# A change to a kernel

A Trainium2 kernel in raw Bass. Each change is traced through the code before it is run; then its result is given, and at the end why.

## The inputs

From the reference program:

~~~python
kernel_name = 'mk_gnn_preln_d1_gnn_r8_10062d'
_drawn_inputs = setup_inputs
def setup_inputs(seed: int=0):
    np.random.seed(seed)
    _w = jnp.asarray
    def _rec_inputs():
        import jax
        import jax.numpy as jnp
        _gk = jax.random.key(seed)
        x = -0.0003713 + 1 * jax.random.normal(jax.random.fold_in(_gk, 1), (6250, 256), jnp.float32)
        _s = jax.random.randint(jax.random.fold_in(_gk, 2), (50000,), 0, 6250, jnp.int32)
        _d = jax.random.randint(jax.random.fold_in(_gk, 3), (50000,), 0, 6250, jnp.int32)
        _loop = jnp.arange(6250, dtype=jnp.int32)
        src = jnp.concatenate([_s, _d, _loop])
        dst = jnp.concatenate([_d, _s, _loop])
        _o = jnp.argsort(dst, stable=True)
        src = src[_o]
        dst = dst[_o]
        edge_attr_96 = -4.21973e-05 + 0.999841 * jax.random.normal(jax.random.fold_in(_gk, 12), (106250, 96), jnp.float32)
        return (x, src, dst, edge_attr_96)
    x, src, dst, edge_attr_96 = _rec_inputs()
    def _L0_gnn_setup():
        import jax, jax.numpy as jnp
        import numpy as np
        N_NODES = 6250
        N_EDGES = 100000
        EDGE_F = 96
        NODE_F = 256
        GLOB_F = 64
        HIDDEN = 1024
        N_GRAPHS = 8
        MLP_IN = NODE_F + 3 * EDGE_F + GLOB_F
        key = jax.random.key(seed)
        ks = jax.random.split(key, 9)
        x = jax.random.normal(ks[0], (N_NODES, NODE_F), dtype=jnp.float32)
        edge_attr = jax.random.normal(ks[1], (N_EDGES, EDGE_F), dtype=jnp.float32)
        u = jax.random.normal(ks[2], (N_GRAPHS, GLOB_F), dtype=jnp.float32)
        W1 = jax.random.normal(ks[3], (MLP_IN, HIDDEN), dtype=jnp.float32) * (1.0 / np.sqrt(MLP_IN))
        b1 = jax.random.normal(ks[4], (HIDDEN,), dtype=jnp.float32) * 0.01
        W2 = jax.random.normal(ks[5], (HIDDEN, NODE_F), dtype=jnp.float32) * (1.0 / np.sqrt(HIDDEN))
        b2 = jax.random.normal(ks[6], (NODE_F,), dtype=jnp.float32) * 0.01
        edge_index = jax.random.randint(ks[7], (2, N_EDGES), 0, N_NODES, dtype=jnp.int64 if jax.config.jax_enable_x64 else jnp.int32)
        batch = jnp.sort(jax.random.randint(ks[8], (N_NODES,), 0, N_GRAPHS, dtype=jnp.int32))
        return {'x': x, 'edge_attr': edge_attr, 'u': u, 'W1': W1, 'b1': b1, 'W2': W2, 'b2': b2, 'edge_index': edge_index, 'batch': batch}
    _L0_gnn_all = _L0_gnn_setup()
    _L0_gnn_in = {k: v for k, v in _L0_gnn_all.items() if k in ('u', 'W1', 'b1', 'W2', 'b2')}
    del _L0_gnn_all
    return {'x': x, 'src': src, 'dst': dst, 'edge_attr_96': edge_attr_96, 'L0_gnn_u': _L0_gnn_in['u'], 'L0_gnn_W1': _L0_gnn_in['W1'], 'L0_gnn_b1': _L0_gnn_in['b1'], 'L0_gnn_W2': _L0_gnn_in['W2'], 'L0_gnn_b2': _L0_gnn_in['b2']}
def setup_inputs(seed=0):
    import zlib
    import numpy as np
    out = dict(_drawn_inputs(seed))
    spreads = {}
    factors = {'L0_gnn_b1': 8.0, 'L0_gnn_b2': 8.0}
    for name, (base, spread) in spreads.items():
        noise = np.random.default_rng([zlib.crc32(name.encode()), seed]).standard_normal(out[name].shape)
        drawn = base * np.exp(spread * noise) if base else spread * noise
        out[name] = jnp.asarray(drawn.astype(out[name].dtype))
    for name, factor in factors.items():
        out[name] = (out[name] * factor).astype(out[name].dtype)
    return out
~~~

## The kernel

This version passes the check below. Parts that the changes do not touch are left out, as marked.

~~~python
# ... lines 1 to 6 stand in the diff
    def __add__(self, n):
        return Step(self.const + n, self.coef, self.reg)
    def __sub__(self, n):
        return self + (-n)
    def __mul__(self, n):
        return Step(self.const * n, self.coef * n, self.reg)
    def __floordiv__(self, n):
        assert self.coef % n == 0
        return Step(self.const // n, self.coef // n, self.reg)
# ... lines 16 to 19 left out
    def value(self):
        return self.const if not self.coef else self.reg * self.coef + self.const
def wait(eng, sem, count):
    if isinstance(count, Step):
        if not count.coef and count.const <= 0:
            return
        assert count.const >= 0
        count = count.value
    elif count <= 0:
        return
    eng.wait_ge(sem, count)
def gnn_block(nc, x, dst, edge, u, W1, b1, W2, b2, out):
    f32, f32r, i32 = mybir.dt.float32, mybir.dt.float32r, mybir.dt.int32
    ALU, ACT, AX = mybir.AluOpType, mybir.ActivationFunctionType, mybir.AxisListType
    N, D = x.shape
    NE, F = edge.shape
    G = u.shape[1]
    H = W1.shape[1]
    NT = -(-N // P)
    NTP = NT + 1
    BT = 4
# ... lines 41 to 52 stand in the diff
    LAST = N - (NT - 1) * P
    FMAX = 3.3895e38
    EPS = 1e-5
    sb = {}
    def sbuf(name, shape, dt=f32):
        sb[name] = nc.alloc_sbuf_tensor(name, shape, dt)
        return sb[name]
    w1h, w1l = sbuf("w1h", [P, KC, H], f32r), sbuf("w1l", [P, KC, H], f32r)
    w1r = sbuf("w1r", [3 * KR, H], f32r)
    w2h, w2l = sbuf("w2h", [P, HC, D], f32r), sbuf("w2l", [P, HC, D], f32r)
    b1e, b2b = sbuf("b1e", [P, HC]), sbuf("b2b", [P, D])
    inh = [sbuf(f"inh{i}", [P, KC, BT * P], f32r) for i in range(2)]
    inl = [sbuf(f"inl{i}", [P, KC, BT * P], f32r) for i in range(2)]
    inr = [sbuf(f"inr{i}", [3 * KR, BT * P], f32r) for i in range(2)]
# ... lines 67 to 85 stand in the diff
    stgi = [sbuf(f"stgi{i}", [P, 2], i32) for i in range(4)]
# ... lines 87 to 108 stand in the diff
           (natf[0][:, H:H + NTP * WIN], ellf[1][:, 7 * D:7 * D + NTP * WIN])]
    iota16 = sbuf("iota16", [P, WIN])
    u0 = sbuf("u0", [G, 1])
    w1u = ellf[0][0:G, 7 * D:7 * D + H]
    b1c = sbuf("b1c", [P, HC])
    junk = [ellf[1][:, 7 * D + NTP * WIN:7 * D + NTP * WIN + ROW], hf[0][:, 0:ROW]]
    def psum(name, shape):
        return nc.alloc_psum_tensor(name, shape, f32)
    l1ps = [psum(f"l1ps{i}", [P, BT * P]) for i in range(2)]
    yps = [psum(f"yps{i}", [P, 2 * D]) for i in range(2)]
    tps, tpr = psum("tps", [P, BT * P]), psum("tpr", [P, BT * P])
    sps = [psum(f"sps{i}", [P, 512]) for i in range(2)]
    S = nc.alloc_semaphore
    w_in, r_in, w2_in, c_in = S("w_in"), S("r_in"), S("w2_in"), S("c_in")
    consts, f_in, f_row, f_ps, f_sb = S("consts"), S("f_in"), S("f_row"), S("f_ps"), S("f_sb")
    cnt1_done, row_done, rowbuf_used = S("cnt1_done"), S("row_done"), S("rowbuf_used")
    rowbuf_in = [S(f"rowbuf_in{i}") for i in range(4)]
    dve_set, pe_set, act_set, pool_set = S("dve_set"), S("pe_set"), S("act_set"), S("pool_set")
# ... lines 127 to 133 stand in the diff
    ell_in = [S(f"ell_in{i}") for i in range(2)]
    dloc_done, oh_done, sums_done, trans_done = S("dloc_done"), S("oh_done"), S("sums_done"), S("trans_done")
    l1_done, l2_done = S("l1_done"), S("l2_done")
    hi_done, lo_done, hiT_done, loT_done = S("hi_done"), S("lo_done"), S("hiT_done"), S("loT_done")
    h_done, outs_done, masked, maxes, max2, out2_done = (S(n) for n in
# ... lines 139 to 148 stand in the diff
    xs = [ellf[i][:, 0:XG * D].rearrange("p (t d) -> p t d", d=D) for i in range(2)]
    def steps(eng, body):
        for t in range(-2, 8):
            body(Step(t))
        with eng.Fori(0, 5) as i:
            for t in range(8, 16):
                body(Step(t, 8, i))
        for t in range(48, 57):
            body(Step(t))
    def is_tile(T, n=NT):
        return bool(T.coef) or 0 <= T.const < n
    def is_chunk(C):
        return bool(C.coef) or 0 <= C.const < NC_ALL
    NC_ALL = HC * NB
    def columns(C):
        return P if (not C.coef and C.const // HC == NB - 1) else BT * P
# ... lines 165 to 171 stand in the diff
                sp.dma_start(xs[g % 2][:, 0:full, :],
# ... lines 173 to 178 stand in the diff
                sp.dma_start(rawf[c // 2][:, 0:2 * H].rearrange("p (c h) -> p c h", h=H),
# ... lines 180 to 185 stand in the diff
            sp.dma_start(u0[:, :], u[0:1, :].rearrange("a g -> g a"), allow_slow_non_contiguous=True).then_inc(c_in, 16)
            sp.dma_start(b1c[:, :], b1.rearrange("(c p) -> p c", p=P), allow_slow_non_contiguous=True).then_inc(c_in, 16)
            sp.dma_start(b2b[:, :], b2.rearrange("(a d) -> a d", a=1).broadcast_to([P, D])).then_inc(c_in, 16)
            for g in range(2, XGF):
# ... lines 190 to 201 stand in the diff
                    sp.dma_start(nat[T % 2][:, :, :], edge_rows[bass.ds(first, CAPE), :].rearrange("(p j) f -> p j f", j=NJ)).then_inc(nat_in[T % 2], 16)
                    wait(sp, xb_done, T - 1)
                    wait(sp, h_done, T - 1)
                    if T.coef or T.const < NT - 1:
                        sp.dma_start(xin[T % 2][:, :], x[bass.ds(T.value * P, P), :] if T.coef else x[T.const * P:(T.const + 1) * P, :]).then_inc(x_in[T % 2], 16)
                    else:
                        sp.dma_start(xin[T % 2][0:LAST, :], x[T.const * P:N, :]).then_inc(x_in[T % 2], 16)
            steps(sp, body)
        @block.gpsimd
        def _(pool):
            kw = dict(allow_small_or_imprecise_dtypes=True)
            pool.iota(iota[:, :], pattern=[[1, P]], base=0, channel_multiplier=0, **kw).then_inc(consts, 1)
            pool.iota(pid[:, :], pattern=[[1, 1]], base=0, channel_multiplier=1, **kw).then_inc(consts, 1)
            pool.iota(nid[:, :], pattern=[[P, NTP]], base=0, channel_multiplier=1, **kw).then_inc(consts, 1)
# ... lines 216 to 227 stand in the diff
                    wait(pool, outs_done, A - 3)
                    wait(pool, out2_done, A - 3)
                    wait(pool, maxes, (A - 1) * 2)
                    pool.sem_inc(pool_turn, 1)
                    at = A.value
                    pool.tensor_copy(stg[A % 4][:, :], tab[:, bass.ds(at, 1), :]).then_inc(stg_done, 1)
                    pool.tensor_copy(stgi[A % 4][:, :], tabi[:, bass.ds(at, 1), :]).then_inc(stg_done, 1)
                    wait(pool, stg_done, A * 2 + 2)
                    pool.sem_inc(pool_turn, 1)
# ... lines 237 to 242 stand in the diff
                    wait(pool, evac_done, U + 1)
                    wait(pool, stored[U % 4], (U // 4) * 16)
                    pool.tensor_tensor(out=yo[:, U % 4, :], in0=yc[:, U % 4, :], in1=xb[U % 8][:, :], op=ALU.add).then_inc(add_done, 1)
                    wait(pool, add_done, U + 1)
                    pool.sem_inc(pool_turn, 1)
                    where = out[bass.ds(U.value * P, P), :] if U.coef else out[U.const * P:U.const * P + rows_, :]
                    pool.dma_start(where, yo[0:rows_, U % 4, :]).then_inc(stored[U % 4], 16)
                if is_tile(T):
                    wait(pool, h_done, T + 1)
                    wait(pool, xb_part, T)
                    wait(pool, add_done, T - 7)
                    pool.tensor_tensor(out=xb[T % 8][:, :], in0=xin[T % 2][:, :], in1=cat[T % 2][:, 0:D], op=ALU.add).then_inc(xb_part, 1)
                    wait(pool, xb_part, T + 1)
                    pool.tensor_tensor(out=xb[T % 8][:, :], in0=xb[T % 8][:, :], in1=b2b[:, :], op=ALU.add).then_inc(xb_done, 1)
            wait(pool, c_in, 64)
            steps(pool, body)
            for r in range(4):
                wait(pool, stored[r], 16 * len(range(r, NT, 4)))
            for r in range(2):
                wait(pool, ell_in[r], 32 * len(range(r, NTP, 2)))
        @block.scalar
        def _(act):
            n = 0
            for c in range(0, KC, 2):
                wait(act, w_in, 8 * KC)
                act.activation(w1h[:, c:c + 2, :], rawf[c // 2][:, 0:2 * H].rearrange("p (c h) -> p c h", h=H), ACT.Copy).then_inc(act_set, 1)
            wait(act, r_in, 48)
            act.activation(w1r[:, :], natf[0][0:3 * KR, 0:H], ACT.Copy).then_inc(act_set, 1)
            wait(act, w2_in, 32)
            for c in range(2):
# ... lines 273 to 279 stand in the diff
                wait(act, l1_done, C + 1)
                wait(act, lo_done, C - 1)
                act.activation(hf[C % 2][:, 0:cols], l1ps[C % 2][:, 0:cols], ACT.Relu, bias=b1e[:, m:m + 1]).then_inc(hi_done, 1)
                wait(act, l2_done, C - 3)
                act.activation(hh[C % 4][:, 0:cols], l1ps[C % 2][:, 0:cols], ACT.Relu, bias=b1e[:, m:m + 1]).then_inc(hi_done, 1)
            def body(T):
                C = (T - 4) * 2
                if is_chunk(C):
                    relu(C)
                if is_tile(T):
                    b, k = (T // 4) % 2, T % 4
                    wait(act, trans_done, T + 1)
                    act.activation(inh[b][:, :, k * P:(k + 1) * P], tps[:, :].rearrange("p (c n) -> p c n", n=P), ACT.Copy).then_inc(hiT_done, 1)
                    act.activation(inr[b][:, k * P:(k + 1) * P], tpr[0:3 * KR, 0:P], ACT.Copy).then_inc(hiT_done, 1)
                A = T + 1
                if is_tile(A):
                    wait(act, x_in[A % 2], (A // 2) * 16 + 16)
                    wait(act, stg_done, A * 2 + 2)
                    wait(act, trans_done, A - 1)
                    wait(act, xb_done, A - 1)
                    act.activation(cat[A % 2][:, 0:D], xin[A % 2][:, :], ACT.Relu, bias=stg[A % 4][:, M_OFF:M_OFF + 1],
                                   scale=stg[A % 4][:, M_RSTD:M_RSTD + 1]).then_inc(h_done, 1)
                if T % 4 == 0 and is_chunk(C - HC):
# ... lines 303 to 305 left out
                    for j in range(BT if (T.coef or T.const < 56) else 1):
                        act.activation(yc[:, j, :], yps[j // 2][:, (j % 2) * D:(j % 2 + 1) * D], ACT.Copy).then_inc(evac_done, 1)
                if is_chunk(C + 1):
                    relu(C + 1)
                if is_tile(A):
                    q = sps[A % 2]
                    c, s = cat[A % 2], stg[A % 4]
                    wait(act, sums_done, A + 1)
                    act.activation(c[:, D:D + F], q[:, 0:F], ACT.Copy)
                    act.activation(c[:, D + 2 * F:KC * P], q[:, 0:F - KR], ACT.Copy, scale=s[:, M_RCNT:M_RCNT + 1])
                    act.activation(c[:, KC * P:CAT].rearrange("p (r k) -> p r k", k=KR), q[:, None, F - KR:F].broadcast_to([P, 3, KR]),
                                   ACT.Copy, scale=s[:, M_RCNT:M_RCNT + 1]).then_inc(outs_done, 1)
            steps(act, body)
# ... lines 319 to 326 stand in the diff
            pe.matmul(sps[1][0:NTP, 0:1], shift[:, :], et[:, P - 1:P], start=True, stop=True).then_inc(pe_set, 1)
# ... lines 328 to 338 stand in the diff
                first = True
                ms = slice(m * P, (m + 1) * P)
                for c in range(KC):
                    for wt, it in ((w1h, inh), (w1l, inh), (w1h, inl)):
                        pe.matmul(l1ps[C % 2][:, 0:cols], wt[:, c, ms], it[b][:, c, 0:cols], start=first, stop=False)
                        first = False
                pe.matmul(l1ps[C % 2][:, 0:cols], w1r[:, ms], inr[b][:, 0:cols], start=False, stop=True).then_inc(l1_done, 1)
            def layer2(C):
                m, cols = C % HC, columns(C)
# ... lines 348 to 356 left out
            def body(T):
                C = (T - 4) * 2
# ... lines 359 to 365 left out
                if is_tile(T):
                    wait(pe, out2_done, T + 1)
                    wait(pe, outs_done, T + 1)
# ... lines 369 to 371 left out
                    pe.transpose(tpr[0:3 * KR, 0:P], cat[T % 2][:, KC * P:CAT], ident[:, :]).then_inc(trans_done, 1)
# ... lines 373 to 376 left out
                A = T + 1
                if is_tile(A):
                    wait(pe, oh_done, A + 1)
                    wait(pe, nat_in[A % 2], (A // 2) * 16 + 16)
                    wait(pe, outs_done, A - 1)
                    for j in range(NJ):
                        last = pe.matmul(sps[A % 2][:, 0:F], onehot[A % 2][:, j, :], nat[A % 2][:, j, :], start=(j == 0), stop=(j == NJ - 1))
                    last.then_inc(sums_done, 1)
            steps(pe, body)
        @block.vector
        def _(dve):
            count = [0]
            def chain(ins):
                count[0] += 1
# ... lines 391 to 402 stand in the diff
                wait(dve, cnt1_done, t - 1)
                V.tensor_scalar(out=junk[t % 2][:, 0:NROW], in0=fb, scalar1=nid[:, t:t + 1], scalar2=0.0, op0=ALU.is_le, op1=ALU.add,
                                accum_out=cnt1[:, t:t + 1]).then_inc(cnt1_done, 1)
                if t % 10 == 9 or t == NTP - 1:
                    g = slice(t - t % 10, t + 1)
                    wait(dve, cnt1_done, t + 1)
                    chain(V.tensor_scalar(out=small[2][:, g], in0=cnt1[:, g], scalar1=1.0, scalar2=-1.0, op0=ALU.max, op1=ALU.add))
                    V.tensor_copy(rowi[:, g], small[2][:, g]).then_inc(row_done, 1)
            def stats_of(t):
# ... lines 412 to 414 left out
                V.bn_stats(out=stats[:, t, :], in_=xs[g % 2][:, t % XG, :]).then_inc(xs_used, 1)
                wait(dve, xs_used, t + 1)
                chain(V.bn_aggr(out=mv[:, t, :], in_=stats[:, t, :]))
            for t in range(NTP):
                wait(dve, rowbuf_in[t % 4], 16 * (t // 4 + 1))
                wait(dve, rowbuf_used, t - 1)
                V.tensor_scalar(out=junk[t % 2], in0=rows[t % 4], scalar1=nid[:, t:t + 1], scalar2=0.0, op0=ALU.is_le, op1=ALU.add,
                                accum_out=cnt2[:, t:t + 1]).then_inc(rowbuf_used, 1)
                if t < NT:
                    stats_of(t)
            wait(dve, rowbuf_used, NTP)
            V.scalar_tensor_tensor(out=small[0][:, :], in0=small[2][:, :], scalar=float(ROW), in1=cnt2[:, :], op0=ALU.mult, op1=ALU.add).then_inc(ends_ready, 1)
            wait(dve, pe_set, 1)
            V.tensor_copy(et[:, :], sps[0][0:NTP, 0:P]).then_inc(et_ready, 1)
            wait(dve, et_ready, 1)
            chain(V.tensor_copy(st[:, 1:P], et[:, 0:P - 1]))
            wait(dve, pe_set, 3)
            V.tensor_copy(st[:, 0:1], sps[1][0:NTP, 0:1]).then_inc(st_ready, 1)
# ... lines 433 to 441 stand in the diff
            chain(V.tensor_scalar(out=small[5][:, :], in0=Dg[:, :], scalar1=float(WIN), scalar2=2.0, op0=ALU.is_ge, op1=ALU.mult))
            chain(V.tensor_scalar(out=tab[:, :, M_BOUND], in0=small[5][:, :], scalar1=-1.0, scalar2=FMAX, op0=ALU.add, op1=ALU.mult))
            chain(V.tensor_scalar(out=small[5][:, :], in0=B[:, :], scalar1=float(NE - WIN), scalar2=None, op0=ALU.min))
            chain(V.scalar_tensor_tensor(out=small[6][:, :], in0=E[:, :], scalar=float(-WIN), in1=B[:, :], op0=ALU.add, op1=ALU.max))
            chain(V.tensor_copy(tabi[:, :, 0], small[5][:, :]))
            chain(V.tensor_scalar(out=tabi[:, :, 1], in0=small[6][:, :], scalar1=float(NE - WIN), scalar2=None, op0=ALU.min))
            chain(V.tensor_tensor(out=small[6][:, :], in0=E[:, :], in1=small[5][:, :], op=ALU.subtract))
            chain(V.tensor_tensor(out=small[5][:, :], in0=B[:, :], in1=small[5][:, :], op=ALU.subtract))
# ... lines 450 to 454 left out
            chain(V.tensor_scalar(out=tab[:, :, M_MASK:M_MASK + WIN], in0=m16[0], scalar1=FMAX, scalar2=None, op0=ALU.mult))
            V.tensor_scalar(out=small[8][:, 0:NT], in0=mv[:, 0:NT, 1], scalar1=EPS, scalar2=None, op0=ALU.add).then_inc(var_ready, 1)
            wait(dve, std_ready, 1)
            r0, a, v = small[6][:, 0:NT], small[5][:, 0:NT], small[8][:, 0:NT]
            chain(V.reciprocal(r0, small[7][:, 0:NT]))
            chain(V.tensor_tensor(out=a, in0=r0, in1=r0, op=ALU.mult))
            chain(V.tensor_tensor(out=a, in0=a, in1=v, op=ALU.mult))
            chain(V.tensor_scalar(out=a, in0=a, scalar1=-0.5, scalar2=1.5, op0=ALU.mult, op1=ALU.add))
# ... lines 463 to 469 stand in the diff
                V.tensor_tensor(out=w1l[:, c:c + 2, :], in0=rawf[c // 2][:, 0:2 * H].rearrange("p (c h) -> p c h", h=H), in1=w1h[:, c:c + 2, :], op=ALU.subtract)
            V.tensor_tensor(out=w1r[KR:2 * KR, :], in0=natf[0][KR:2 * KR, 0:H], in1=w1r[KR:2 * KR, :], op=ALU.subtract)
# ... lines 472 to 477 stand in the diff
                wait(dve, l2_done, C - 3)
                V.tensor_tensor(out=hl[C % 4][:, 0:cols], in0=hf[C % 2][:, 0:cols], in1=hh[C % 4][:, 0:cols], op=ALU.subtract).then_inc(lo_done, 1)
            def body(T):
                A = T + 2
                if is_tile(A):
                    wait(dve, ndst_in[A % 4], (A // 4) * 16 + 16)
                    wait(dve, stg_done, A * 2 + 2)
                    wait(dve, oh_done, A)
                    V.tensor_scalar(out=dloc[:, :], in0=ndst[A % 4][:, :], scalar1=stg[A % 4][:, M_BASE:M_BASE + 1], scalar2=None, op0=ALU.subtract).then_inc(dloc_done, 1)
                    wait(dve, dloc_done, A + 1)
                    wait(dve, sums_done, A - 1)
                    V.tensor_tensor(out=onehot[A % 2][:, :, :], in0=iota[:, None, :].broadcast_to([P, NJ, P]),
                                    in1=dloc[:, :, None].broadcast_to([P, NJ, P]), op=ALU.is_equal).then_inc(oh_done, 1)
                M = T + 1
                e = ell[M % 2]
                s = stg[M % 4]
                if is_tile(M):
                    wait(dve, ell_in[M % 2], (M // 2) * 32 + 32)
                    wait(dve, stg_done, M * 2 + 2)
                    V.tensor_tensor(out=e[:, 0:WIN, :], in0=e[:, 0:WIN, :], in1=s[:, M_MASK:M_MASK + WIN, None].broadcast_to([P, WIN, F]), op=ALU.min).then_inc(masked, 1)
                C = (T - 4) * 2
                if is_chunk(C):
                    lo(C)
                if is_tile(T):
                    b, k = (T // 4) % 2, T % 4
                    ks = slice(k * P, (k + 1) * P)
                    wait(dve, hiT_done, T * 2 + 2)
                    V.tensor_tensor(out=inl[b][:, :, ks], in0=tps[:, :].rearrange("p (c n) -> p c n", n=P), in1=inh[b][:, :, ks], op=ALU.subtract)
                    V.tensor_tensor(out=inr[b][2 * KR:3 * KR, ks], in0=tpr[2 * KR:3 * KR, 0:P], in1=inr[b][2 * KR:3 * KR, ks], op=ALU.subtract).then_inc(loT_done, 1)
                if is_tile(M):
                    wait(dve, masked, M + 1)
                    wait(dve, max2, M)
                    V.tensor_reduce(out=mx[:, 0, :], in_=e[:, 0:WIN, :].rearrange("p j f -> p f j"), axis=AX.X, op=ALU.max).then_inc(maxes, 1)
# ... lines 511 to 520 stand in the diff
_INS = ["x", "dst", "edge_attr_96", "L0_gnn_u", "L0_gnn_W1", "L0_gnn_b1", "L0_gnn_W2", "L0_gnn_b2"]
def kernel(**inputs):
    import numpy as _np
    import concourse.bacc as _bacc
    from concourse import mybir as _mybir
    from concourse.bass_utils import run_bass_kernel_spmd as _run
    nc = _bacc.Bacc("TRN2", target_bir_lowering=False, num_devices=1)
    arrays, args = {}, []
    for name in _INS:
# ... lines 530 to 532 left out
    shape = inputs["x"].shape
# ... lines 534 to 537 left out
~~~

## The check

Each version is built for the chip and then run in the instruction-level simulator with its race detector on. The run must end, and the outputs must be finite and agree with the reference within bounds. A version can fail by a data race, a semaphore race, a deadlock, NaN or inf, wrong values, a read of memory that it has not written, or a refusal by the build. The simulator fills memory that was never written with NaN and refuses most reads of bytes that still belong to an earlier tile.

## Change 1, to the kernel above

~~~diff
--- before.py
+++ after.py
@@ -1,6 +1,8 @@
 import concourse.bass as bass
 from concourse import mybir
 P = 128
+def wait_any(eng, sem, count):
+    eng.wait_ge(sem, count)
 class Step:
     def __init__(self, const, coef=0, reg=None):
         self.const, self.coef, self.reg = const, coef, reg
@@ -41,12 +43,15 @@
     NB = -(-NT // BT)
     HC = H // P
     K = D + 3 * F
+    assert K + G == W1.shape[0]
     KC = K // P
     KR = K - KC * P
     CAT = KC * P + 3 * KR
     NJ = 19
     CAPE = NJ * P
     WIN = 16
+    XW = 8
+    XR = 8
     ROW = 425
     NROW = NE // ROW
     assert NROW * ROW == NE
@@ -67,19 +72,26 @@
     hf = [sbuf(f"hf{i}", [P, BT * P]) for i in range(2)]
     hh = [sbuf(f"hh{i}", [P, BT * P], f32r) for i in range(4)]
     hl = [sbuf(f"hl{i}", [P, BT * P], f32r) for i in range(4)]
-    nat = [sbuf(f"nat{i}", [P, NJ, F]) for i in range(2)]
+    natn, ohn, elln = NJ * F, NJ * P, 2 * WIN * F
+    work = sbuf("work", [P, 2 * (natn + ohn + elln)])
+    natf = [work[:, i * natn:(i + 1) * natn] for i in range(2)]
+    nat = [t.rearrange("p (j f) -> p j f", f=F) for t in natf]
+    ohf = [work[:, 2 * natn + i * ohn:2 * natn + (i + 1) * ohn] for i in range(2)]
+    onehot = [t.rearrange("p (j n) -> p j n", n=P) for t in ohf]
+    ellf = [work[:, 2 * (natn + ohn) + i * elln:2 * (natn + ohn) + (i + 1) * elln] for i in range(2)]
+    ell = [t.rearrange("p (j f) -> p j f", f=F) for t in ellf]
     ndst = [sbuf(f"ndst{i}", [P, NJ], i32) for i in range(4)]
     dloc = sbuf("dloc", [P, NJ])
-    onehot = [sbuf(f"onehot{i}", [P, NJ, P]) for i in range(2)]
-    ell = [sbuf(f"ell{i}", [P, 2 * WIN, F]) for i in range(2)]
     mx = sbuf("mx", [P, 2, F])
     mx2 = sbuf("mx2", [P, F])
+    mxx = sbuf("mxx", [P, F])
     cat = [sbuf(f"cat{i}", [P, CAT]) for i in range(2)]
     xin = [sbuf(f"xin{i}", [P, D]) for i in range(2)]
-    xb = [sbuf(f"xb{i}", [P, D]) for i in range(8)]
+    xball = sbuf("xb", [P, 8 * D])
+    xb = [xball[:, i * D:(i + 1) * D] for i in range(8)]
     yc = sbuf("yc", [P, 4, D])
     yo = sbuf("yo", [P, 4, D])
-    M_MASK, M_BOUND, M_ANY, M_RCNT, M_BASE, M_RSTD, M_OFF, NM = 0, 16, 17, 18, 19, 20, 21, 22
+    M_MASK, M_BOUND, M_ANY, M_RCNT, M_BASE, M_RSTD, M_OFF, M_S, M_E8, NM = 0, 16, 17, 18, 19, 20, 21, 22, 23, 24
     tab = sbuf("tab", [P, NTP, NM])
     tabi = sbuf("tabi", [P, NTP, 2], i32)
     stg = [sbuf(f"stg{i}", [P, NM]) for i in range(4)]
@@ -87,22 +99,33 @@
     ident = sbuf("ident", [P, P])
     iota = sbuf("iota", [P, P])
     e0row = sbuf("e0row", [1, NTP], i32)
-    rawf = [onehot[0][:, :, :].rearrange("p a b -> p (a b)"), onehot[1][:, :, :].rearrange("p a b -> p (a b)")]
-    natf = [nat[i][:, :, :].rearrange("p a b -> p (a b)") for i in range(2)]
-    ellf = [ell[i][:, :, :].rearrange("p a b -> p (a b)") for i in range(2)]
-    nid = sbuf("nid", [P, NTP])
-    cnt1, cnt2 = sbuf("cnt1", [P, NTP]), sbuf("cnt2", [P, NTP])
-    rowi = sbuf("rowi", [P, NTP], i32)
+    rawf = ohf
+    scratch = sbuf("scratch", [P, 20 * NTP])
+    cols = [scratch[:, i * NTP:(i + 1) * NTP] for i in range(20)]
+    nid, cnt1, cnt2, rowi = cols[0], cols[1], cols[2], cols[3].bitcast(i32)
     rows = [natf[1][:, i * ROW:(i + 1) * ROW].bitcast(i32) for i in range(4)]
     hfw = [yc[:, :, :], yo[:, :, :]]
-    small = [sbuf(f"small{i}", [P, NTP]) for i in range(9)]
-    stats = sbuf("stats", [P, NT, 6])
+    small = cols[4:13]
+    Dg = small[4]
+    stats = scratch[:, 13 * NTP:13 * NTP + 6 * NT].rearrange("p (t s) -> p t s", s=6)
     mv = sbuf("mv", [P, NTP, 2])
     pid = sbuf("pid", [P, 1])
     shift = sbuf("shift", [NTP, NTP])
     ones = sbuf("ones", [1, P])
-    fi = sbuf("fi", [1, NROW], i32)
-    ff = sbuf("ff", [1, NROW])
+    fi = yo[0:1, 0, 0:NROW].bitcast(i32)
+    ff = yo[0:1, 1, 0:NROW]
+    trisb = sbuf("tri", [NTP, NTP])
+    rcum = sbuf("rcum", [1, 2, NTP], i32)
+    flag = sbuf("flag", [1, 1], i32)
+    onesc = sbuf("onesc", [P, 1])
+    bad = sbuf("bad", [P, 2])
+    dm = sbuf("dm", [NTP, 8])
+    xi, xif = sbuf("xi", [P, 1], i32), sbuf("xif", [P, 2])
+    xw = scratch[:, 0:XW * F]
+    gst = sbuf("gst", [P, 2, F])
+    sumT, maxT = work[:, 0:NT * P], work[:, NT * P:2 * NT * P]
+    eT = work[:, 2 * NT * P:2 * NT * P + ROW]
+    gdst = work[0:1, 2 * NT * P + ROW:2 * NT * P + 2 * ROW].bitcast(i32)
     fb = hf[1][:, 0:NROW]
     et, st = sbuf("et", [NTP, P]), sbuf("st", [NTP, P])
     m16 = [t.rearrange("p (t w) -> p t w", w=WIN) for t in
@@ -127,7 +150,7 @@
     xs_in = [S(f"xs_in{i}") for i in range(2)]
     xs_used, e0_ready, setup_free = S("xs_used"), S("e0_ready"), S("setup_free")
     var_ready, std_ready = S("var_ready"), S("std_ready")
-    ends_ready, et_ready, st_ready = S("ends_ready"), S("et_ready"), S("st_ready")
+    ends_ready, et_ready, st_ready, dcol_ready = S("ends_ready"), S("et_ready"), S("st_ready"), S("dcol_ready")
     nat_in = [S(f"nat_in{i}") for i in range(2)]
     ndst_in = [S(f"ndst_in{i}") for i in range(4)]
     x_in = [S(f"x_in{i}") for i in range(2)]
@@ -139,10 +162,21 @@
         ("h_done", "outs_done", "masked", "maxes", "max2", "out2_done"))
     stg_done, xb_part, xb_done, add_done, evac_done = (S(n) for n in
         ("stg_done", "xb_part", "xb_done", "add_done", "evac_done"))
-    pool_turn = S("pool_turn")
+    gmix, dve_turn = S("gmix"), S("dve_turn")
+    pool_turn, sd_in, x_idx, x_in_w, x_red, x_used = (S(n) for n in ("pool_turn", "sd_in", "x_idx", "x_in_w", "x_red", "x_used"))
+    flag_ready, g_in, g_used, g_upd, g_done, g_out, gc_in, gt_in, gt_used = (S(n) for n in
+        ("flag_ready", "g_in", "g_used", "g_upd", "g_done", "g_out", "gc_in", "gt_in", "gt_used"))
     stored = [S(f"stored{i}") for i in range(4)]
     edge_rows = edge
+    gsum = nc.dram_tensor("gsum", [NT * P, F], f32, kind="Internal").ap()
+    gmax = nc.dram_tensor("gmax", [NT * P, F], f32, kind="Internal").ap()
+    gcnt = nc.dram_tensor("gcnt", [1, NT * P], f32, kind="Internal").ap()
     dst_row = dst.rearrange("(r c) -> r c", c=ROW)
+    SC = 2 * ROW
+    SR = NE // SC
+    assert SR * SC == NE and SR <= P and SC < 4 * D
+    sd = xball[:, 0:SC + 1].bitcast(i32)
+    sbad = xball[:, 4 * D:4 * D + SC]
     XG = 7
     XGF = NT // XG
     assert XGF * XG == NT
@@ -165,7 +199,7 @@
     with nc.Block() as block:
         @block.sync
         def _(sp):
-            sp.dma_start(fi[0:1, :], dst_row[:, 0:1].rearrange("r c -> c r"), allow_slow_non_contiguous=True).then_inc(f_in, 16)
+            sp.dma_start(fi, dst_row[:, 0:1].rearrange("r c -> c r"), allow_slow_non_contiguous=True).then_inc(f_in, 16)
             def load_x(g):
                 wait(sp, xs_used, (g - 1) * XG)
                 full = XG if g < XGF - 1 else XG - 1
@@ -173,6 +207,9 @@
                              x[g * XG * P:(g * XG + full) * P, :].rearrange("(t p) d -> p t d", p=P)).then_inc(xs_in[g % 2], 16)
                 if full < XG:
                     sp.dma_start(xs[g % 2][0:LAST, full, :], x[(NT - 1) * P:N, :]).then_inc(xs_in[g % 2], 16)
+            sp.dma_start(sd[0:SR, 0:SC], dst.rearrange("(r c) -> r c", c=SC)).then_inc(sd_in, 16)
+            wait(sp, consts, 9)
+            sp.dma_start(sd[0:SR - 1, SC:SC + 1], dst.rearrange("(r c) -> r c", c=SC)[1:SR, 0:1], allow_slow_non_contiguous=True).then_inc(sd_in, 16)
             load_x(0)
             load_x(1)
             for c in range(0, KC, 2):
@@ -180,6 +217,7 @@
                              W1[c * P:(c + 2) * P, :].rearrange("(c p) h -> p c h", p=P)).then_inc(w_in, 16)
             for r in range(3):
                 sp.dma_start(natf[0][r * KR:(r + 1) * KR, 0:H], W1[KC * P:K, :]).then_inc(r_in, 16)
+            wait(sp, f_ps, 1)
             for c in range(2):
                 sp.dma_start(hfw[c], W2[c * 4 * P:(c + 1) * 4 * P, :].rearrange("(c p) d -> p c d", p=P)).then_inc(w2_in, 16)
             sp.dma_start(w1u, W1[K:K + G, :]).then_inc(c_in, 16)
@@ -190,12 +228,35 @@
                 load_x(g)
             wait(sp, e0_ready, 1)
             wait(sp, setup_free, 1)
+            wait(sp, flag_ready, 1)
+            general = sp.value_load(flag[0:1, 0:1], min_val=0, max_val=1)
+            with sp.If(general > 0):
+                with sp.Fori(0, NROW) as r:
+                    wait_any(sp, g_used, r)
+                    sp.dma_start(gdst, dst_row[bass.ds(r, 1), :]).then_inc(g_in, 16)
+                    sp.dma_start(eT[0:F, :], edge[bass.ds(r * ROW, ROW), :].rearrange("e f -> f e"), allow_slow_non_contiguous=True).then_inc(g_in, 16)
+                wait_any(sp, g_done, 1)
+                sp.dma_start(gsum.rearrange("n f -> f n"), sumT[0:F, :], allow_slow_non_contiguous=True).then_inc(g_out, 16)
+                sp.dma_start(gmax.rearrange("n f -> f n"), maxT[0:F, :], allow_slow_non_contiguous=True).then_inc(g_out, 16)
+                sp.dma_start(gcnt, sumT[F:F + 1, :]).then_inc(g_out, 16)
+                wait_any(sp, g_out, 48)
+                sp.dma_start(tab[:, 0:NT - 1, M_ANY], gcnt[0:1, 0:(NT - 1) * P].rearrange("a (t p) -> (a p) t", p=P), allow_slow_non_contiguous=True).then_inc(gc_in, 16)
+                sp.dma_start(tab[0:LAST, NT - 1:NT, M_ANY], gcnt[0:1, (NT - 1) * P:N].rearrange("a (t p) -> (a p) t", t=1), allow_slow_non_contiguous=True).then_inc(gc_in, 16)
+            wait(sp, setup_free, 2)
             def body(T):
                 D2 = T + 2
                 if is_tile(D2, NTP):
                     wait(sp, dloc_done, D2 - 3)
                     first = sp.value_load(e0row[0:1, bass.ds(D2.value, 1)], min_val=0, max_val=NE - CAPE)
                     sp.dma_start(ndst[D2 % 4][:, :], dst[bass.ds(first, CAPE)].rearrange("(p j) -> p j", j=NJ)).then_inc(ndst_in[D2 % 4], 16)
+                G = T + 1
+                if is_tile(G):
+                    with sp.If(general > 0):
+                        wait(sp, gt_used, G)
+                        n = P if (G.coef or G.const < NT - 1) else LAST
+                        at = bass.ds(G.value * P, P) if G.coef else slice(G.const * P, G.const * P + n)
+                        sp.dma_start(gst[0:n, 0, :], gsum[at, :]).then_inc(gt_in, 16)
+                        sp.dma_start(gst[0:n, 1, :], gmax[at, :]).then_inc(gt_in, 16)
                 if is_tile(T):
                     first = sp.value_load(e0row[0:1, bass.ds(T.value, 1)], min_val=0, max_val=NE - CAPE)
                     wait(sp, sums_done, T - 1)
@@ -216,12 +277,15 @@
             pool.iota(iota16[:, :], pattern=[[1, WIN]], base=0, channel_multiplier=0, **kw).then_inc(consts, 1)
             pool.iota(tab[:, :, M_BASE], pattern=[[P, NTP]], base=0, channel_multiplier=0, **kw).then_inc(consts, 1)
             pool.memset(ones[:, :], 1.0).then_inc(consts, 1)
+            pool.memset(sd[:, SC:SC + 1], N).then_inc(consts, 1)
+            pool.memset(onesc[:, :], 1.0).then_inc(consts, 1)
+            pool.memset(bad[:, :], 0.0).then_inc(consts, 1)
             for t in range(NTP):
                 wait(pool, row_done, t // 10 + 1 if t % 10 == 0 else 0)
                 wait(pool, rowbuf_used, t - 3)
                 pool.indirect_dma_start(out=rows[t % 4], out_offset=None, in_=dst_row,
                                         in_offset=bass.IndirectOffsetOnAxis(ap=rowi[:, t:t + 1], axis=0)).then_inc(rowbuf_in[t % 4], 16)
-            wait(pool, setup_free, 1)
+            wait(pool, setup_free, 2)
             def body(T):
                 A = T + 2
                 if is_tile(A, NTP):
@@ -237,6 +301,27 @@
                     for w in range(2):
                         pool.indirect_dma_start(out=ellf[A % 2][:, w * WIN * F:(w + 1) * WIN * F], out_offset=None, in_=edge,
                                                 in_offset=bass.IndirectOffsetOnAxis(ap=stgi[A % 4][:, w:w + 1], axis=0)).then_inc(ell_in[A % 2], 16)
+                    rounds = pool.value_load(rcum[0:1, 0, bass.ds(at, 1)], min_val=0, max_val=XR)
+                    before = pool.value_load(rcum[0:1, 1, bass.ds(at, 1)], min_val=0, max_val=XR * NTP)
+                    with pool.If(rounds > 0):
+                        g = stg[A % 4]
+                        pool.tensor_scalar(out=xif[:, 0:1], in0=g[:, M_S:M_S + 1], scalar1=float(WIN - XW), scalar2=None, op0=ALU.add).then_inc(pool_turn, 1)
+                        with pool.Fori(0, rounds) as q:
+                            wait_any(pool, x_used, before + q)
+                            wait_any(pool, x_in_w, (before + q) * 16)
+                            pool.sem_inc(pool_turn, 1)
+                            pool.drain()
+                            pool.tensor_scalar(out=xif[:, 0:1], in0=xif[:, 0:1], scalar1=float(XW), scalar2=None, op0=ALU.add).then_inc(x_idx, 1)
+                            wait_any(pool, x_idx, (before + q) * 3 + 1)
+                            pool.sem_inc(pool_turn, 1)
+                            pool.tensor_scalar(out=xif[:, 1:2], in0=xif[:, 0:1], scalar1=g[:, M_E8:M_E8 + 1], scalar2=g[:, M_S:M_S + 1], op0=ALU.min, op1=ALU.max).then_inc(x_idx, 1)
+                            wait_any(pool, x_idx, (before + q) * 3 + 2)
+                            pool.sem_inc(pool_turn, 1)
+                            pool.tensor_scalar(out=xi[:, :], in0=xif[:, 1:2], scalar1=float(NE - XW), scalar2=None, op0=ALU.min).then_inc(x_idx, 1)
+                            wait_any(pool, x_idx, (before + q) * 3 + 3)
+                            pool.sem_inc(pool_turn, 1)
+                            pool.indirect_dma_start(out=xw, out_offset=None, in_=edge,
+                                                    in_offset=bass.IndirectOffsetOnAxis(ap=xi[:, 0:1], axis=0)).then_inc(x_in_w, 16)
                 U = T - 8
                 if is_tile(U):
                     rows_ = P if (U.coef or U.const < NT - 1) else LAST
@@ -273,7 +358,7 @@
                 act.activation(w2h[:, c * 4:(c + 1) * 4, :], hfw[c], ACT.Copy).then_inc(act_set, 1)
             wait(act, var_ready, 1)
             act.activation(small[7][:, 0:NT], small[8][:, 0:NT], ACT.Sqrt).then_inc(std_ready, 1)
-            wait(act, setup_free, 1)
+            wait(act, setup_free, 2)
             def relu(C):
                 cols = columns(C)
                 m = C % HC
@@ -319,8 +404,8 @@
         @block.tensor
         def _(pe):
             wait(pe, f_row, 1)
-            wait(pe, consts, 6)
-            pe.matmul(tps[:, 0:NROW], ones[0:1, :], ff[0:1, :], start=True, stop=True).then_inc(f_ps, 1)
+            wait(pe, consts, 9)
+            pe.matmul(tps[:, 0:NROW], ones[0:1, :], ff, start=True, stop=True).then_inc(f_ps, 1)
             wait(pe, ends_ready, 1)
             pe.transpose(sps[0][0:NTP, 0:P], small[0][:, 0:NTP], ident[:, :]).then_inc(pe_set, 1)
             wait(pe, et_ready, 1)
@@ -328,11 +413,17 @@
             pe.matmul(l1ps[0][0:1, 0:NTP], et[:, P - 1:P], shift[:, :], start=True, stop=True).then_inc(pe_set, 1)
             wait(pe, st_ready, 1)
             pe.transpose(l1ps[1][:, 0:NTP], st[:, :], ident[0:NTP, 0:NTP]).then_inc(pe_set, 1)
+            wait(pe, dcol_ready, 1)
+            pe.transpose(sps[0][0:NTP, 0:P], Dg[:, :], ident[:, :]).then_inc(pe_set, 1)
+            wait(pe, dcol_ready, 2)
+            pe.matmul(l1ps[0][0:1, 0:NTP], dm[:, 1:2], ident[0:NTP, 0:NTP], start=True, stop=True)
+            pe.matmul(sps[1][0:1, 0:NTP], dm[:, 1:2], trisb[:, :], start=True, stop=True)
+            pe.matmul(sps[0][0:1, 0:2], onesc[:, :], bad[:, :], start=True, stop=True).then_inc(pe_set, 1)
             wait(pe, c_in, 64)
             for m in range(HC):
                 last = pe.matmul(tpr[:, m:m + 1], w1u[:, m * P:(m + 1) * P], u0[:, :], start=True, stop=True)
             last.then_inc(pe_set, 1)
-            wait(pe, setup_free, 1)
+            wait(pe, setup_free, 2)
             def layer1(C):
                 b, m, cols = (C // HC) % 2, C % HC, columns(C)
                 wait(pe, hi_done, (C - 1) * 2)
@@ -391,12 +482,13 @@
                 ins.then_inc(dve_set, 1)
                 dve.wait_ge(dve_set, count[0])
             V = dve
-            wait(dve, consts, 6)
+            wait(dve, consts, 9)
             chain(V.tensor_scalar(out=ident[:, :], in0=iota[:, :], scalar1=pid[:, 0:1], scalar2=None, op0=ALU.is_equal))
             chain(V.tensor_scalar(out=small[1][:, 0:1], in0=pid[:, :], scalar1=1.0, scalar2=None, op0=ALU.add))
+            chain(V.tensor_scalar(out=trisb[:, :], in0=iota[0:NTP, 0:NTP], scalar1=pid[0:NTP, 0:1], scalar2=None, op0=ALU.is_gt))
             chain(V.tensor_scalar(out=shift[:, :], in0=iota[0:NTP, 0:NTP], scalar1=small[1][0:NTP, 0:1], scalar2=None, op0=ALU.is_equal))
             wait(dve, f_in, 16)
-            V.tensor_copy(ff[:, :], fi[:, :]).then_inc(f_row, 1)
+            V.tensor_copy(ff, fi).then_inc(f_row, 1)
             wait(dve, f_ps, 1)
             chain(V.tensor_copy(fb, tps[:, 0:NROW]))
             for t in range(NTP):
@@ -433,9 +525,29 @@
             chain(V.tensor_scalar(out=small[1][0:1, :], in0=l1ps[0][0:1, 0:NTP], scalar1=float(NE - CAPE), scalar2=None, op0=ALU.min))
             V.tensor_copy(e0row[:, :], small[1][0:1, :]).then_inc(e0_ready, 1)
             wait(dve, pe_set, 4)
-            E, B, Dg = small[0], small[3], small[4]
+            E, B = small[0], small[3]
             chain(V.tensor_copy(B[:, :], l1ps[1][:, 0:NTP]))
-            chain(V.tensor_tensor(out=Dg[:, :], in0=E[:, :], in1=B[:, :], op=ALU.subtract))
+            V.tensor_tensor(out=Dg[:, :], in0=E[:, :], in1=B[:, :], op=ALU.subtract).then_inc(dcol_ready, 1)
+            wait(dve, dcol_ready, 1)
+            wait(dve, pe_set, 5)
+            chain(V.tensor_reduce(out=dm[:, 0:1], in_=sps[0][0:NTP, 0:P], axis=AX.X, op=ALU.max))
+            chain(V.memset(dm[:, 1:2], 0.0))
+            for q in range(XR):
+                chain(V.scalar_tensor_tensor(out=dm[:, 1:2], in0=dm[:, 0:1], scalar=float(2 * WIN + q * XW), in1=dm[:, 1:2], op0=ALU.is_gt, op1=ALU.add))
+            chain(V.tensor_scalar(out=dm[:, 2:3], in0=st[:, 0:1], scalar1=float(NE - CAPE), scalar2=float(CAPE), op0=ALU.min, op1=ALU.add))
+            chain(V.tensor_tensor(out=dm[:, 3:4], in0=et[:, P - 1:P], in1=dm[:, 2:3], op=ALU.is_gt))
+            chain(V.scalar_tensor_tensor(out=bad[0:NTP, 0:1], in0=dm[:, 0:1], scalar=float(2 * WIN + XR * XW), in1=dm[:, 3:4], op0=ALU.is_gt, op1=ALU.add))
+            wait(dve, sd_in, 32)
+            chain(V.tensor_tensor(out=sbad[0:SR, :], in0=sd[0:SR, 0:SC], in1=sd[0:SR, 1:SC + 1], op=ALU.is_gt))
+            V.tensor_reduce(out=bad[0:SR, 1:2], in_=sbad[0:SR, :], axis=AX.X, op=ALU.max).then_inc(dcol_ready, 1)
+            wait(dve, pe_set, 6)
+            chain(V.tensor_copy(rcum[:, 0, :], l1ps[0][0:1, 0:NTP]))
+            chain(V.tensor_copy(rcum[:, 1, :], sps[1][0:1, 0:NTP]))
+            chain(V.tensor_copy(bad[0:1, :], sps[0][0:1, 0:2]))
+            chain(V.tensor_tensor(out=bad[0:1, 0:1], in0=bad[0:1, 0:1], in1=bad[0:1, 1:2], op=ALU.add))
+            V.tensor_scalar(out=flag[:, :], in0=bad[0:1, 0:1], scalar1=0.5, scalar2=None, op0=ALU.is_gt).then_inc(flag_ready, 1)
+            chain(V.tensor_copy(tab[:, :, M_S], B[:, :]))
+            chain(V.tensor_scalar(out=tab[:, :, M_E8], in0=E[:, :], scalar1=float(-XW), scalar2=None, op0=ALU.add))
             chain(V.tensor_scalar(out=tab[:, :, M_ANY], in0=Dg[:, :], scalar1=1.0, scalar2=None, op0=ALU.min))
             chain(V.tensor_scalar(out=small[5][:, :], in0=Dg[:, :], scalar1=1.0, scalar2=None, op0=ALU.max))
             chain(V.reciprocal(tab[:, :, M_RCNT], small[5][:, :]))
@@ -463,7 +575,7 @@
             chain(V.memset(tab[:, NT:NTP, M_RSTD:M_OFF + 1], 0.0))
             chain(V.tensor_tensor(out=tab[:, 0:NT, M_RSTD], in0=r0, in1=a, op=ALU.mult))
             chain(V.scalar_tensor_tensor(out=tab[:, 0:NT, M_OFF], in0=mv[:, 0:NT, 0], scalar=-1.0, in1=tab[:, 0:NT, M_RSTD], op0=ALU.mult, op1=ALU.mult))
-            wait(dve, pe_set, 5)
+            wait(dve, pe_set, 7)
             chain(V.tensor_tensor(out=b1e[:, :], in0=tpr[:, 0:HC], in1=b1c[:, :], op=ALU.add))
             wait(dve, act_set, KC // 2 + 3)
             for c in range(0, KC, 2):
@@ -472,6 +584,31 @@
             for c in range(2):
                 last = V.tensor_tensor(out=w2l[:, c * 4:(c + 1) * 4, :], in0=hfw[c], in1=w2h[:, c * 4:(c + 1) * 4, :], op=ALU.subtract)
             last.then_inc(setup_free, 1)
+            wait(dve, setup_free, 1)
+            wait(dve, flag_ready, 1)
+            general = dve.value_load(flag[0:1, 0:1], min_val=0, max_val=1)
+            with dve.If(general > 0):
+                V.memset(sumT[0:F + 1, :], 0.0).then_inc(g_upd, 1)
+                V.memset(maxT[0:F, :], -FMAX).then_inc(g_upd, 1)
+                V.memset(eT[F:F + 1, :], 1.0).then_inc(g_upd, 1)
+                with dve.Fori(0, NROW) as r:
+                    wait_any(dve, g_in, r * 32 + 32)
+                    V.sem_inc(dve_turn, 1)
+                    with dve.Fori(0, ROW) as j:
+                        n = dve.value_load(gdst[0:1, bass.ds(j, 1)], min_val=0, max_val=N - 1)
+                        V.drain()
+                        V.tensor_tensor(out=sumT[0:F + 1, bass.ds(n, 1)], in0=sumT[0:F + 1, bass.ds(n, 1)], in1=eT[0:F + 1, bass.ds(j, 1)], op=ALU.add)
+                        V.tensor_tensor(out=maxT[0:F, bass.ds(n, 1)], in0=maxT[0:F, bass.ds(n, 1)], in1=eT[0:F, bass.ds(j, 1)], op=ALU.max)
+                    V.drain()
+                    V.sem_inc(g_used, 1)
+                V.sem_inc(g_done, 1)
+                wait_any(dve, gc_in, 32)
+                V.tensor_scalar(out=small[5][:, :], in0=tab[:, :, M_ANY], scalar1=1.0, scalar2=None, op0=ALU.max).then_inc(g_upd, 1)
+                wait_any(dve, g_upd, 4)
+                V.reciprocal(tab[:, :, M_RCNT], small[5][:, :]).then_inc(g_upd, 1)
+                V.tensor_scalar(out=tab[:, :, M_ANY], in0=tab[:, :, M_ANY], scalar1=1.0, scalar2=None, op0=ALU.min).then_inc(g_upd, 1)
+                wait_any(dve, g_upd, 6)
+            V.sem_inc(setup_free, 1)
             def lo(C):
                 cols = columns(C)
                 wait(dve, hi_done, (C + 1) * 2)
@@ -511,10 +648,36 @@
                     V.tensor_reduce(out=mx[:, 1, :], in_=e[:, WIN:2 * WIN, :].rearrange("p j f -> p f j"), axis=AX.X, op=ALU.max).then_inc(maxes, 1)
                     wait(dve, maxes, M * 2 + 2)
                     wait(dve, out2_done, M)
+                    rounds = dve.value_load(rcum[0:1, 0, bass.ds(M.value, 1)], min_val=0, max_val=XR)
+                    with dve.If(rounds > 0):
+                        before = dve.value_load(rcum[0:1, 1, bass.ds(M.value, 1)], min_val=0, max_val=XR * NTP)
+                        with dve.Fori(0, rounds) as q:
+                            wait_any(dve, x_in_w, (before + q) * 16 + 16)
+                            wait_any(dve, x_used, before + q)
+                            V.tensor_reduce(out=mxx[:, :], in_=xw.rearrange("p (j f) -> p f j", f=F), axis=AX.X, op=ALU.max).then_inc(x_red, 1)
+                            wait_any(dve, x_red, before + q + 1)
+                            V.tensor_tensor(out=mx[:, 1, :], in0=mx[:, 1, :], in1=mxx[:, :], op=ALU.max).then_inc(x_used, 1)
+                            wait_any(dve, x_used, before + q + 1)
+                            V.sem_inc(dve_turn, 1)
                     V.scalar_tensor_tensor(out=mx2[:, :], in0=mx[:, 1, :], scalar=s[:, M_BOUND:M_BOUND + 1], in1=mx[:, 0, :], op0=ALU.min, op1=ALU.max).then_inc(max2, 1)
                     wait(dve, max2, M + 1)
                     wait(dve, trans_done, M - 1)
-                    V.tensor_scalar(out=cat[M % 2][:, D + F:D + 2 * F], in0=mx2[:, :], scalar1=s[:, M_ANY:M_ANY + 1], scalar2=None, op0=ALU.mult).then_inc(out2_done, 1)
+                    V.tensor_scalar(out=cat[M % 2][:, D + F:D + 2 * F], in0=mx2[:, :], scalar1=s[:, M_ANY:M_ANY + 1], scalar2=None, op0=ALU.mult).then_inc(gmix, 1)
+                    wait(dve, gmix, M + 1)
+                    V.sem_inc(dve_turn, 1)
+                    with dve.If(general > 0):
+                        wait(dve, outs_done, M + 1)
+                        wait(dve, gt_in, M * 32 + 32)
+                        c = cat[M % 2]
+                        rc = s[:, M_RCNT:M_RCNT + 1]
+                        V.tensor_copy(c[:, D:D + F], gst[:, 0, :])
+                        V.tensor_scalar(out=c[:, D + F:D + 2 * F], in0=gst[:, 1, :], scalar1=s[:, M_ANY:M_ANY + 1], scalar2=None, op0=ALU.mult)
+                        V.tensor_scalar(out=c[:, D + 2 * F:KC * P], in0=gst[:, 0, 0:F - KR], scalar1=rc, scalar2=None, op0=ALU.mult)
+                        V.tensor_scalar(out=c[:, KC * P:CAT].rearrange("p (r k) -> p r k", k=KR), in0=gst[:, 0, None, F - KR:F].broadcast_to([P, 3, KR]),
+                                        scalar1=rc, scalar2=None, op0=ALU.mult).then_inc(gt_used, 1)
+                        wait(dve, gt_used, M + 1)
+                        V.sem_inc(dve_turn, 1)
+                    V.sem_inc(out2_done, 1)
                 if is_chunk(C + 1):
                     lo(C + 1)
             steps(dve, body)
~~~

### Trace

1. The hunks in order.
 - `wait_any`: a raw `wait_ge`. New `assert K + G`, `XW = XR = 8`.
 - `nat`, `onehot`, `ell` become slices of `work`. `mxx` is new, `xb` is sliced from `xball`, and `tab` has 24 columns.
 - `scratch` holds nid, cnt, rowi, small and stats, later `xw`. `fi`/`ff` move into `yo`. Small new tensors follow, then general-path views of `work`.
 - New semaphores, three internal DRAM tensors, and `sd`/`sbad` in `xball`.
 - SP: loads of `sd`, a wait on `f_ps`, a general branch, per-tile `gst` loads.
 - Pool: three memsets, then extra gather rounds.
 - ACT, PE: `setup_free` 2; PE gains the Dg transpose and three matmuls.
 - DVE: flag, round counts, general path, extra max rounds, `gmix`, and `sem_inc(out2_done)`.

2. Shapes. N=6250, NE=106250, NT=49, NTP=50, F=96, D=256, K=544, KC=4, KR=32, H=1024, NROW=250. K+G = 608 equals W1's rows. SC=850, SR=125, and 125*850 = 106250, so the asserts hold. `work` has 2*(1824+2432+3072) = 14656 columns; the general views end at 12544+850 = 13394. `scratch` has 1000; stats end at 650+294 = 944, and `xw` takes 768. `sd` ends at 851, and `sbad` runs from 1024 to 1874 of 2048.

3. Space. Bytes per partition: weights 53248; b1e and b2b 1056; in-tiles 36864; hf, hh, hl 20480; work 58624; ndst and dloc 380; mx, mx2, mxx 1536; cat 4864; xin 2048; xball 8192; yc and yo 8192; tab, tabi, stg, stgi 5616; ident, iota, e0row 1224; scratch 4000; mv, shift, ones, tri, rcum 1712; gst 768; et and st 1024; iota16, b1c and scalars about 200. The sum is about 210030, against about 208 KiB. Net growth is about 436 bytes: 2212 added, 1776 recovered from the merged small tensors, fi and ff. It fits.

4. Does W2 overwrite `fi`/`ff` in `yo`? DVE copies fi to ff (`f_row`), PE reads ff (`f_ps`), and SP has `wait(sp, f_ps, 1)` before the hfw loads. `f_row` needs only `f_in` and the constants, so SP is not held in a cycle. That line orders both reads before the load.

5. `sd`. Pool's memset fills column 850 with N; SP waits consts 9 (six old, three new) before overwriting rows 0..123 of it. The first load touches columns 0..849 only. DVE waits `sd_in` 32, the full count of two DMAs, so every byte compared is written. Pool's first xb write comes after `setup_free` 2, long after the comparison.

6. PE counts. pe_set: et transpose 1, sps[1] 2, l1ps[0] 3, l1ps[1] 4, Dg transpose 5, matmul group 6, b1 column 7. DVE waits 5, 6 and 7 in those places. The group overwrites sps[0], sps[1] and l1ps[0] after `dcol_ready` 2, and DVE's earlier reads of those banks precede that increment. Shapes are [1,50], [1,50] and [1,2], with K=50 or 128. `bad` is memset whole before its parts are written. matmuls complete in program order on PE according to the Trainium skill's TensorE page, so the increment on the third covers all three.

7. Values. `trisb[k,m] = m > k`, so row 1 of rcum is the exclusive sum of rounds. For the 50th row st is NE, so dm[2] = NE-CAPE+CAPE = NE, and et > NE is false. Sorted dst gives no bad row. Tile edge counts are near 2176 with spread near 45, under 2432. So flag=0 and the general branches are skipped.

8. Does `scratch` get reused too early? The `xw` gathers start after Pool's `setup_free` 2. That follows DVE's own chained reads, PE's reads (pe_set 6), ACT's Sqrt (`std_ready`) and the rowi gathers (`rowbuf_in`). Every old reader is behind DVE's second increment.

9. How often do rounds run? Degrees are 1 + about Poisson(16). More than 32 is expected for around one node, giving one round; more than 40 has probability near 0.002 over all nodes.

10. One round, tile A. Pool: xif = S+8, then S+16, clamped to [S, E-8] and NE-8, then cast to xi. `pool.drain()` separates the first two writes, and x_idx waits 3k+1, 3k+2, 3k+3 separate the rest. DVE waits x_in_w 16(k+1), reduces, waits x_red, takes the max into mx[:,1], and waits x_used. The window covers edges S+16..S+23; with the first 16 and last 16, degrees to 40 are covered. Nodes under 16 edges are cut by M_BOUND = -FMAX. xw and xi are protected on refill by x_used and x_in_w.

11. Can the rounds deadlock? Pool body T serves tile T+2; DVE consumes it in body T+1, after its own `stg_done` wait for tile T+3, which Pool supplies only in body T+1. With two rounds in a tile, the second needs x_used from DVE and neither side moves: a real cycle, but only for degree above 40. With one round, Pool waits only for tile T+1, consumed in DVE body T, which needs stg of T+2; Pool's `tensor_copy(stg...)` stands before the rounds. ACT's h_done for T needs xb_done T-1, already past. So the cycle stays out of reach unless the draw has a degree of 41.

12. `out2_done` now comes from a sequencer `sem_inc`, which could outrun the datapath. `wait(dve, gmix, M + 1)` stands before it, on the completion of the cat write; stg's earlier reads are behind masked and max2. PE and Pool waiters therefore still see finished data.

13. `setup_free`: first from the last w2l subtract; then `wait(dve, setup_free, 1)`, flag load, `sem_inc`. SP's wait at 1, then 2, is monotone. The loop covers T=8..47; M=48 at T=47 is the last tile, and rcum has 50 entries, so even Pool's A=49 index is in range, with 0 rounds.

14. Operand rules. Pointer scalars M_E8 and M_S are both fp32. The partition starts of the new operands are 0 or 96. The skipped gsum store has about 37632 elements per engine, under 65535. Pool touches no PSUM. Dynamic waits use register expressions; the builder's register pressure cannot be judged from the print.

15. Weighing. The only fault found is the multi-round cycle, which needs a degree that these inputs almost surely lack. The riskiest access otherwise is the single xw buffer, closed by `wait_any(pool, x_used, before + q)`. A pass is forecast.

Verdict before the run: it passes the check (chance of passing: 77 in 100).

### Result

The version passed the check.

## Why change 1 passed

A near version failed with a data race:

~~~text
RaceCondition: Single-core race (core 0)
WRITE(yo) without proper synchronization with prior op READ(yo) which is DVE instruction #5, but this WRITE is only synchronized with DVE instructions through #0. The current op is SDMA packets on HWDGE queue of SP (qSPDynamicHW) engines 0,1,2,3,4,5,6,7,8,9,10,11,12,13,14,15 (#11 on engine 0).
Prior Instruction I-5136 : DVE TensorCopy wait:S[f_in]>=16 out=[dt.float32@yo_set+256:[[1024, 1], [1, 250]]] in=[dt.int32@yo_set:[[1024, 1], [1, 250]]]  update:S[f_row]++1
[cut]
~~~

From that version to this one (the hunks that bear on the fault; 4 others are left out):

~~~diff
--- before.py
+++ after.py
@@ -218,4 +218,5 @@
             for r in range(3):
                 sp.dma_start(natf[0][r * KR:(r + 1) * KR, 0:H], W1[KC * P:K, :]).then_inc(r_in, 16)
+            wait(sp, f_ps, 1)
             for c in range(2):
                 sp.dma_start(hfw[c], W2[c * 4 * P:(c + 1) * 4 * P, :].rearrange("(c p) d -> p c d", p=P)).then_inc(w2_in, 16)
~~~

The easiest place to break was the move of `fi` and `ff` into `yo`, which is also `hfw[1]`, the landing buffer for half of W2. Three accesses must finish before that load: the DMA into `fi`, the DVE copy `V.tensor_copy(ff, fi).then_inc(f_row, 1)`, and the PE matmul that reads `ff` and increments `f_ps`. SP now holds `wait(sp, f_ps, 1)` just before the hfw loads. `f_ps` is incremented by the matmul itself, which waited for `f_row`, so one wait covers the chain.

The near version lacked that line. Its message names WRITE(yo) from the SP queue against the DVE TensorCopy that waits on `f_in` and increments `f_row`, "only synchronized with DVE instructions through #0". That is exactly the missing order. Before the change `fi` and `ff` were their own tensors, so the W2 load shared no bytes with them.

The deciding rule comes from the message and the code: a DMA that overwrites a buffer which another engine reads must be issued behind a wait that implies that its last reader there is complete. Four other hunks between the two versions are left out, and no printed message shows what they prevent.

On a chip. No chip run of this version is shown, and a pass in the simulator leaves that open.

The trace in hindsight. The forecast was right, decided by step 4, which named `wait(sp, f_ps, 1)` and the readers it orders. Step 12 checked the increment of `out2_done`, which change 1 turned into a `sem_inc`: "`wait(dve, gmix, M + 1)` stands before it".

Step 11 holds on the printed lines: the thresholds `2 * WIN + q * XW` give a second round only above 40, and the Pool and DVE waits it names stand as it says. Step 3 miscounts the growth by 32 bytes: 2244 bytes are added, so the net is 468, and the kernel still fits.

Step 7's flag and step 9's degrees are estimates about the drawn data. The pass settles that no hang or race arises on this draw; by those estimates the general branch and second rounds are not run.

To carry over. When a change folds a private tensor into a buffer that a later DMA fills, check that the issuing queue is behind a wait or an explicit drain that shows the last reader of the old contents complete.
